# A change to a kernel

A Trainium2 kernel in raw Bass for eight cores. Each change is traced through the code before it is run; then its result is given, and at the end why.

## The inputs

From the reference program:

~~~python
kernel_name = 'mk_vit_tower_postln_d2_tok_img1024_r4_f86a9c'
~~~

The reference program's inputs, by name, type and shape, before any split over the cores:

~~~text
x: float32 [32, 3, 96, 96]
L0_tok_W: float32 [256, 768]
L0_tok_b: float32 [256]
L0_tok_cls_token: float32 [1, 1, 256]
L0_tok_pos_embedding: float32 [1, 37, 256]
L0_attn_q_heads: float32 [256, 256]
L0_attn_k_heads: float32 [256, 256]
L0_attn_v_heads: float32 [256, 256]
L0_attn_output_proj: float32 [256, 256]
L0_ffn_Wr: float32 [8, 256]
L0_ffn_We: float32 [8, 256, 256]
L1_attn_w_q: float32 [16, 64, 256]
L1_attn_w_k: float32 [16, 64, 256]
L1_attn_w_v: float32 [16, 64, 256]
L1_attn_w_o: float32 [1024, 256]
L1_ffn_w_gate: float32 [1024, 256]
L1_ffn_w_up: float32 [1024, 256]
L1_ffn_w_down: float32 [256, 1024]
~~~

## The kernel

This version passes the check below. Parts that the changes do not touch are left out, as marked.

~~~python
from contextlib import ExitStack
import numpy as np
import concourse.bass as bass
from concourse import mybir
F32 = mybir.dt.float32
F32R = mybir.dt.float32r
BF16 = mybir.dt.bfloat16
U32 = mybir.dt.uint32
ALU = mybir.AluOpType
ACT = mybir.ActivationFunctionType
AX = mybir.AxisListType
B, SIDE, PATCH, CH = 32, 96, 16, 3
CORES, PAIRS = 8, 2
PER_SIDE = SIDE // PATCH
S = PER_SIDE * PER_SIDE + 1
IMG = B // CORES // PAIRS
IMAGES = PAIRS * IMG
SLOT = 64
GT = SLOT * (IMG - 1) + S
T = IMAGES * S
TS = IMAGES * SLOT
D = 256
PD = CH * PATCH * PATCH
KP = PD // 128
KD = D // 128
# ... lines 26 to 31 left out
E = 8
CAP = int(S * 2 / E * 1.5) + 1
FF = 1024
KF = FF // 128
# ... lines 36 to 39 left out
WARM_NOPS = 60
WARM_Q = 4
WARM_NORM = 6
WARM_YS = 3
# ... lines 44 to 50 stand in the diff
PLACES = 32
TAKEN = 100.0
CHUNKS = (2, 2, 1, 1)
CHUNK_AT = tuple(sum(CHUNKS[:i]) for i in range(len(CHUNKS) + 1))
# ... lines 55 to 57 left out
C_PLACE = C_IOTA + E
C_WR = C_PLACE + CAP
C_ALL = C_WR + KD * E
X_CLS = KD * S
X_TOKB = X_CLS + KD
X_HALF = X_TOKB + KD
# ... lines 64 to 72 stand in the diff
    ("qk1", 6, 0), ("qk1", 7, 1), ("s1", 1, 2, 3), ("pt1", 0, 6, 7), ("v1", 2, 4), ("v1", 3, 5), ("ot1", 0, 0, 1),
    ("pt1", 1, 2, 3), ("wsum", 2, 4), ("y1t", 0, 6), ("y1t", 1, 7), ("ot1", 1, 4, 5), ("y1", 0, 6), ("y1", 1, 7),
    ("xqt", 0, 0), ("gu", 0, 1), ("gu", 1, 2), ("gu", 2, 3), ("gu", 3, 4), ("xqt", 1, 5),
    ("gu", 4, 0), ("gu", 6, 7), ("gu", 5, 1), ("gu", 7, 2), ("hqt", 0, 3), ("hqt", 1, 4), ("down", 0, 1), ("hqt", 2, 5), ("hqt", 3, 0),
    ("down", 1, 7))
BANKS_OF = {f[0:2]: f[2:] for f in FILLINGS}
KINDS = list(dict.fromkeys(f[0] for f in FILLINGS))
def vit_tower(nc, consts, xw, qk0w, v0w, o0w, we, qk1w, v1w, o1w, wg, wu, wd, out):
    ctx = ExitStack()
    with ctx:
        def sb(name, shape, dt=F32):
            return ctx.enter_context(nc.sbuf_tensor(name, shape, dt))
        def of_pairs(name, shape, dt=F32):
            return [sb(f"{name}_{g}", shape, dt) for g in range(PAIRS)]
        def sem(name):
            return ctx.enter_context(nc.semaphore(name))
        cst = sb("cst", [128, C_ALL])
        ident = cst[:, 0:128]
        mask_f = cst[0:GT, C_MASK:C_MASK + S]
        before_f = cst[0:GT, C_BEFORE:C_BEFORE + GT]
        iota = cst[0:GT, C_IOTA:C_IOTA + E]
        place_of = cst[0:GT, C_PLACE:C_PLACE + CAP]
        wr_t = cst[:, C_WR:C_WR + KD * E].rearrange("p (k e) -> p k e", k=KD)
# ... lines 96 to 98 left out
        ones = sb("ones", [128, 128])
# ... lines 100 to 124 left out
        we_raw = sb("we_raw", [128, KD * E * D])
        we_t = we_raw[:, :].rearrange("p (u k n) -> p u k n", u=E // 2, k=KD)
# ... lines 127 to 140 left out
        q0, k0_of = sb("q0", [128, KD, T]), sb("k0_of", [128, 2, KD, T])
        v0 = sb("v0", [128, IMAGES, HP, 2 * (D0 + 1)])
        p = [sb(f"p_{b}", [GT, 16, SLOT]) for b in range(2)]
        pt = sb("pt", [GT, 16, 2 * SLOT])
        nmax = [sb(f"nmax_{b}", [GT, 2, 8]) for b in range(2)]
        psums = [sb(f"psums_{b}", [GT, 16]) for b in range(2)]
        pshare = [sb(f"pshare_{b}", [GT, 16]) for b in range(2)]
        rsum = of_pairs("rsum", [GT, H])
# ... lines 149 to 155 stand in the diff
        xs = sb("xs", [128, PAIRS, KD, E, PLACES])
        ys = of_pairs("ys", [128, 2, D])
        top = sb("top", [GT, PAIRS, 8])
        top_at = sb("top_at", [GT, PAIRS, 8], U32)
        top_atf = sb("top_atf", [GT, PAIRS, 2])
        onehot = sb("onehot", [GT, PAIRS, 2, E])
        chosen = sb("chosen", [GT, PAIRS, E], BF16)
        gap = sb("gap", [GT, PAIRS])
        egap = sb("egap", [GT, PAIRS])
        esum = sb("esum", [GT, PAIRS])
        share = sb("share", [GT, PAIRS])
        gate1 = sb("gate1", [GT, PAIRS, E])
        gate2 = sb("gate2", [GT, PAIRS, E])
        gates = sb("gates", [GT, PAIRS, E])
        h3 = of_pairs("h3", [GT, D])
        h2 = of_pairs("h2", [GT, D])
        h2t = sb("h2t", [128, KD, TS])
        h2t_hi = of_pairs("h2t_hi", [128, KD, GT], F32R)
        h2t_lo = of_pairs("h2t_lo", [128, KD, GT], F32R)
        y1t = sb("y1t", [128, KD, IMAGES * SLOT])
        o1t = sb("o1t", [128, KO, IMAGES * SLOT])
        lack = of_pairs("lack", [GT, D])
        nh3 = of_pairs("nh3", [GT, D])
        cmax = of_pairs("cmax", [GT, 1])
        cmax127 = of_pairs("cmax127", [GT, 1])
        xstep = of_pairs("xstep", [GT, 1])
        xscale = of_pairs("xscale", [GT, 1])
        xstep2 = of_pairs("xstep2", [GT, 1])
        hstep = of_pairs("hstep", [GT, 1])
        hstep127 = of_pairs("hstep127", [GT, 1])
        hleast = of_pairs("hleast", [GT, 1])
        xqt = of_pairs("xqt", [128, KD, GT], BF16)
# ... lines 188 to 194 left out
        hmax = of_pairs("hmax", [GT, 1])
        hsize = of_pairs("hsize", [GT, 1])
        hscale = of_pairs("hscale", [GT, 1])
        ystep = of_pairs("ystep", [GT, 1])
        xgu = of_pairs("xgu", [GT, 1])
        yunit = of_pairs("yunit", [GT, 1])
        hqt = of_pairs("hqt", [128, KF, GT], BF16)
        res = of_pairs("res", [128, D])
        stats = of_pairs("stats", [GT, 4, 6])
        mv = of_pairs("mv", [GT, 4, 2])
        var_eps = of_pairs("var_eps", [GT, 4])
        rstd = of_pairs("rstd", [GT, 4])
# ... lines 207 to 213 stand in the diff
        v1w_hi_ready, v1w_lo_ready = sem("v1w_hi_ready"), sem("v1w_lo_ready")
        whole_h2t, h2t_ready = sem("whole_h2t"), sem("h2t_ready")
        o1t_ready = sem("o1t_ready")
        nmax_ready, p_exp = [sem("nmax0_ready"), sem("nmax1_ready")], [sem("p0_exp"), sem("p1_exp")]
# ... lines 218 to 223 left out
        ones_ready, ones_b_ready = sem("ones_ready"), sem("ones_b_ready")
# ... lines 225 to 227 left out
        winv_ready, gu_sq_ready, gu_size_ready = sem("winv_ready"), sem("gu_sq_ready"), sem("gu_size_ready")
        wround, wclip, wq_ready = sem("wround"), sem("wclip"), sem("wq_ready")
        rsum_ready = sem("rsum_ready")
        ln_stats = sem("ln_stats")
# ... lines 232 to 237 stand in the diff
        esum_ready, share_ready = sem("esum_ready"), sem("share_ready")
        gate1_ready, gate2_ready = sem("gate1_ready"), sem("gate2_ready")
        cmax_ready, cmax127_ready, xstep_ready, xscale_ready = sem("cmax_ready"), sem("cmax127_ready"), sem("xstep_ready"), sem("xscale_ready")
        hstep127_ready, hleast_ready = sem("hstep127_ready"), sem("hleast_ready")
# ... lines 242 to 249 left out
        def bank_of(kind, n=0):
            return banks[BANKS_OF[kind, n][0]]
        def half_banks(kind, n):
            b = BANKS_OF[kind, n][0]
# ... lines 254 to 256 left out
        def drained_when(kind, n):
            if kind == "k0":
                return drained[kind], 2
            if kind in ("v0", "xs"):
                return drained[kind], 2
            if kind == "ye":
# ... lines 263 to 270 stand in the diff
                return (relu_ready, hid_ready)[n % 2], n // 2 + 1
            if kind == "wsum":
                return wmean_ready, n + 1
            if kind == "ot1":
                return o1t_ready, 2 * n + 2
            return drained[kind], n + 1
        claimed = []
        holders = {i: [] for i in range(8)}
        def claim(pe, kind, n=0):
            want = FILLINGS[len(claimed)]
            assert want[0:2] == (kind, n), f"{kind} {n} out of order"
            claimed.append((kind, n))
            for held in dict.fromkeys(h for i in want[2:] for h in holders[i]):
                if held[0] in ("pt0", "pt1"):
                    pe.wait_ge(pt_even[int(held[0][2])], held[1] + 1)
                    pe.wait_ge(pt_odd[int(held[0][2])], held[1] + 1)
                else:
                    pe.wait_ge(*drained_when(*held))
            for i in want[2:]:
                holders[i] = [(kind, n)]
            return bank_of(kind, n)
# ... lines 292 to 300 left out
        def rows(ps, n, width=GT):
            return ps[:, 0:n * width].rearrange("p (k t) -> p k t", k=n)
# ... lines 303 to 312 left out
        def ot1_ps(b, a):
            return psum[:, BANKS_OF["ot1", b][a], 0:4 * PAIRS * S].rearrange("p (k g s) -> p k g s", k=4, s=S)
# ... lines 315 to 318 left out
        def _(sp):
            for i in range(len(CHUNKS)):
                c = slice(i and X_AT + CHUNK_AT[i] * (T + D), X_AT + CHUNK_AT[i + 1] * (T + D))
                sp.dma_start(space_xw[:, c], blocks(xw, 128 * c.start, c.stop - c.start)).then_inc(w_in[f"xw{i}"], 16)
            for i, kind in ((1, "k0"), (0, "q0")):
                c = slice(i * D, (i + 1) * D)
                sp.dma_start(qk0w_t[:, :, c], blocks(qk0w, 128 * KD * D * i, KD * D).rearrange("p (k n) -> p k n", k=KD)).then_inc(w_in[kind], 16)
            sp.dma_start(cst[:, :], consts).then_inc(w_in["const"], 16)
            sp.dma_start(v0w_t, v0w).then_inc(w_in["v0"], 16)
            sp.dma_start(o0w_t, o0w).then_inc(w_in["o0"], 16)
            sp.dma_start(v1w_raw, v1w).then_inc(w_in["v1"], 16)
            for j in range(4):
                c = slice(1024 * j, 1024 * j + 1024)
                sp.dma_start(we_raw[:, c], we[:, c]).then_inc(w_in[f"we{j}"], 16)
            sp.dma_start(ff_raw[0][:, :], wg).then_inc(w_in["gate"], 16)
            sp.dma_start(qk1w_t[:, :, 0:W1], qk1w[:, :, 0:W1]).then_inc(w_in["qk1a"], 16)
            sp.dma_start(ff_raw[1][:, :], wu).then_inc(w_in["up"], 16)
            sp.dma_start(qk1w_t[:, :, W1:], qk1w[:, :, W1:]).then_inc(w_in["qk1b"], 16)
            sp.dma_start(ff_raw[2][:, :], wd).then_inc(w_in["down"], 16)
            sp.dma_start(o1w_raw, o1w).then_inc(w_in["o1"], 16)
# ... lines 339 to 343 left out
        def _(pe):
            def mm(o, l, r, first=True, last=True):
                return nc.tensor.matmul(o, l, r, start=first, stop=last)
# ... lines 347 to 350 left out
            def flip(ps, src, blocks, size=128, id_=None, step=GT):
                for i in range(blocks):
                    last = nc.tensor.transpose(ps[0:size, i * step:i * step + GT], src[:, i * size:(i + 1) * size],
                                               (ident if id_ is None else id_)[0:GT, 0:GT])
                return last
            def keep_warm(n, bank):
                for _ in range(n):
                    mm(bank[:, :].rearrange("p (r n) -> p r n", r=4), ones_b[:, :], ones_b[:, :].unsqueeze(1).to_broadcast([128, 4, 128]))
# ... lines 359 to 363 left out
            def embed():
                ps = [claim(pe, "tok", m) for m in range(KD)]
                for i in range(len(CHUNKS)):
                    pe.wait_ge(w_in[f"xw{i}"], 16)
                    for m in range(KD):
                        for k in range(CHUNK_AT[i], CHUNK_AT[i + 1]):
                            last = mm(ps[m][:, 0:T], tokw_t[:, k, m * 128:(m + 1) * 128], x_in[:, k, :], k == 0, k == KP - 1)
                            if k == KP - 1:
                                last.then_inc(full["tok"], 1)
            def project0(kind, at):
                ps = claim(pe, kind)
                pe.wait_ge(w_in[kind], 16)
                for k in range(KD):
                    pe.wait_ge(drained["tok"], k + 1)
# ... lines 378 to 381 left out
                last.then_inc(full[kind], 1)
            def values0():
                ps = claim(pe, "v0")
                pe.wait_ge(w_in["v0"], 16)
# ... lines 386 to 391 left out
                last.then_inc(full["v0"], 1)
            def tile_of(kind, b, z, a, x, n):
                return psum[side(a), BANKS_OF[kind, b][z], x * S:(x + n) * S].rearrange("p (x s) -> p x s", s=S)
            def masks(layer, b):
                kind = f"s{layer}"
                claim(pe, kind, b)
                ps = half_banks(kind, b)
                for z in range(2):
                    mm(ps[:, z], ident_b[0:GT, 0:GT], mask_b[:, :].unsqueeze(1).to_broadcast([GT, 4 * PAIRS, S]), True, False)
            def scores0(b):
                if b == 0:
                    pe.wait_ge(drained["q0"], 1)
                    pe.wait_ge(drained["k0"], 2)
                for i in range(IMAGES):
                    for z in range(2):
                        r = slice(64 * b + 32 * z, 64 * b + 32 * z + 32)
                        for t in range(KD):
                            last = mm(tile_of("s0", b, z, t, 2 * i, 2), q0[r, t, image(0, i)], k0_of[r, :, t, image(0, i)], False, i == IMAGES - 1)
                last.then_inc(full["s0"], 1)
            def scores1(b):
                pe.wait_ge(drained["qk1"], 4 * b + 4)
                for n in range(IMAGES):
                    for i in range(4):
                        for z in range(2):
                            r = slice(64 * z, 64 * z + 64)
                            q, k = q1[r, 4 * b + i, image(0, n)], k1[r, 4 * b + i, image(0, n)]
                            last = mm(tile_of("s1", b, z, i % 2, i // 2 * IMAGES + n, 1), q, k.unsqueeze(1), False, n == IMAGES - 1 and i > 1)
                last.then_inc(full["s1"], 1)
            def p_flip(layer, b):
                kind = f"pt{layer}"
                claim(pe, kind, b)
# ... lines 423 to 427 left out
                for m in range(8):
                    last = nc.tensor.transpose(banks[BANKS_OF[kind, b][m // 4]][0:GT, m % 4 * GT:(m % 4 + 1) * GT], pairs_of[:, m, 0:GT],
                                               ident[0:GT, 0:GT])
                last.then_inc(full[kind], 1)
            def mix0(b, g):
                if b == 0:
                    claim(pe, "o0", g)
                ps = bank_of("o0", g)
                pe.wait_ge(drained["v0"], 2)
# ... lines 437 to 441 left out
                for n in range(4 * b, 4 * b + 4):
                    j, t = n // 2, n % 2
                    for a in range(IMG):
                        i = IMG * g + a
                        last = mm(ps[side(a, SLOT), n * w:(n + 1) * w], pt[:, 4 * j + i, side(t, SLOT)], v0[0:GT, i, n, :])
                if b == 1:
                    last.then_inc(full["o0"], 1)
            def out0_flip(g):
                ps = claim(pe, "t0", g)
                pe.wait_ge(drained["o0"], g + 1)
                flip(ps, o0[g], KD).then_inc(full["t0"], 1)
            def residual0(g):
                ps = claim(pe, "y0", g)
                for k in range(KD):
                    mm(ps[0:GT, k * 128:(k + 1) * 128], h0t[:, k, tokens(g)], ident, k == 0, False)
            def out0(g):
                pe.wait_ge(w_in["o0"], 16)
                pe.wait_ge(drained["t0"], g + 1)
# ... lines 460 to 480 stand in the diff
                pe.wait_ge(chosen_ready, 1)
                mm(ps[0:GT, 0:PAIRS * E], before_b[:, :], chosen[:, :, :].rearrange("p g e -> p (g e)")).then_inc(full["place"], 1)
# ... lines 483 to 488 stand in the diff
                            c = (KD * g + k) * SLOTS
                            last = mm(psum[:, BANKS_OF["xs", 0][a], c:c + SLOTS], h1[g][side(a), k * 128:(k + 1) * 128], slot_of[side(a), g, :, :])
                last.then_inc(full["xs"], 1)
            def spread_flip(g):
                ps = claim(pe, "gt", g)
                pe.wait_ge(spread_ready, IMG)
                flip(ps, spread[:, g, :, :].rearrange("p e x -> p (e x)"), 2).then_inc(full["gt"], 1)
            def experts(g, u):
                ps = claim(pe, "ye", g) if u == 0 else bank_of("ye", g)
                if g == 0:
                    pe.wait_ge(drained["xs"], 2)
                for k in range(KD):
                    for z in range(4):
                        e = 4 * u + z
                        if g == 0:
                            pe.wait_ge(w_in[f"we{e // 2}"], 16)
                        last = mm(ps[PLACES * z:PLACES * z + PLACES, u * D:(u + 1) * D], xs[:, g, k, e, :],
                                  we_t[:, e // 2, k, e % 2 * D:(e % 2 + 1) * D], k == 0, k == KD - 1)
                if u == 1:
                    last.then_inc(full["ye"], 1)
            def combine(g):
                pe.wait_ge(drained["gt"], g + 1)
                pe.wait_ge(ys_ready[g], 1)
                for u in range(2):
                    last = mm(bank_of("acc", g)[0:GT, 0:D], spread_t[g][:, u, :], ys[g][:, u, :], False, u == 1)
                last.then_inc(full["acc"], 1)
            def h2_flip(g):
                ps = claim(pe, "h2t", g)
                pe.wait_ge(h2_ready, g + 1)
                flip(ps, h2[g], KD).then_inc(full["h2t"], 1)
            def values1(g, u):
                ps = claim(pe, "v1", 2 * g + u)
# ... lines 521 to 528 left out
            def project1(f):
                ps = claim(pe, "qk1", f)
                pe.wait_ge(w_in["qk1a" if f < 4 else "qk1b"], 16)
                if f == 0:
                    pe.wait_ge(whole_h2t, PAIRS)
                for m in range(2):
                    for k in range(KD):
                        c = (2 * f + m) * 128
                        last = mm(ps[:, m * T:(m + 1) * T].rearrange("p (i s) -> p i s", s=S), qk1w_t[:, k, c:c + 128],
                                  packed(h2t[:, k, :]), k == 0, k == KD - 1)
                last.then_inc(full["qk1"], 1)
            def mix1(b):
                claim(pe, "ot1", b)
                pe.wait_ge(pt_even[1], b + 1)
                pe.wait_ge(pt_odd[1], b + 1)
                for g in range(PAIRS):
                    pe.wait_ge(drained["v1"], 2 * g + b + 1)
                    for i in range(4):
                        for z in range(2):
                            for a in range(IMG):
# ... lines 549 to 551 left out
                                last = mm(psum[64 * y:64 * y + 64, BANKS_OF["ot1", b][a], c:c + S], v1[g][side(a), D1 * h:D1 * h + D1],
                                          pt[side(a), 8 * b + PAIRS * k + g, side(y)])
                last.then_inc(full["ot1"], 1)
            def out1(m, start, stop):
                if start == 0:
                    claim(pe, "y1t", m)
                    pe.wait_ge(w_in["o1"], 16)
                pe.wait_ge(o1t_ready, 2 * (start // 4) + 2)
                ps = bank_of("y1t", m)[:, 0:T].rearrange("p (i s) -> p i s", s=S)
                for k in range(start, stop):
                    last = mm(ps, o1w_t[:, k, m * 128:(m + 1) * 128], packed(o1t[:, k, :]), k == 0, k == KO - 1)
                if stop == KO:
                    last.then_inc(full["y1t"], 1)
            def y1_flip(g):
                ps = claim(pe, "y1", g)
                pe.wait_ge(drained["y1t"], KD)
                for m in range(KD):
                    last = nc.tensor.transpose(ps[0:GT, m * 128:(m + 1) * 128], y1t[:, m, tokens(g)], ident)
                last.then_inc(full["y1"], 1)
            def xr_flip(g):
                ps = claim(pe, "xqt", g)
                if g == 0:
                    keep_warm(WARM_FFN, ps)
                pe.wait_ge(xr_ready, g + 1)
                flip(ps, xr[g], KD).then_inc(full["xqt"], 1)
            def gate_up(g, u):
                ps = claim(pe, "gu", 4 * g + u)
# ... lines 579 to 582 left out
                for k in range(KD):
                    last = mm(ps[0:GT, :], xqt[g][:, k, :], w[:, k, (u // 2) * 512:(u // 2) * 512 + 512], k == 0, k == KD - 1)
                last.then_inc(full["gu"], 1)
            def hidr_flip(g, u):
                ps = claim(pe, "hqt", 2 * g + u)
# ... lines 588 to 591 left out
                flip(ps, hidr[g][:, 512 * u:512 * u + 512], 4).then_inc(full["hqt"], 1)
            def down(g):
                ps = claim(pe, "down", g)
                pe.wait_ge(wq_ready, 3)
                for k in range(KF):
                    if k % 4 == 0:
                        pe.wait_ge(*drained_when("hqt", 2 * g + k // 4))
                    last = mm(ps[0:GT, 0:D], hqt[g][:, k, :], down_q[:, k, :], k == 0, k == KF - 1)
                last.then_inc(full["down"], 1)
            def sum_sizes(i):
                ps = claim(pe, "wsum", i)
                pe.wait_ge(ones_ready, 1)
                pe.wait_ge(wabs_ready, 2 * i + 2)
                for half in range(2):
                    last = mm(ps[:, 0:1], ones[:, :], wabs[:, 2 * i + half:2 * i + half + 1], half == 0, half == 1)
                last.then_inc(full["wsum"], 1)
# ... lines 608 to 610 left out
            keep_warm(WARM_Q, banks[7])
            project0("k0", D)
            project0("q0", 0)
            pe.wait_ge(tables_ready, 7)
            masks(0, 0)
            masks(0, 1)
# ... lines 617 to 622 stand in the diff
            mix0(0, 1)
            mix0(1, 0)
            mix0(1, 1)
            residual0(0)
            out0_flip(0)
            residual0(1)
# ... lines 629 to 641 stand in the diff
            spread_flip(0)
            spread_flip(1)
            experts(1, 0)
            combine(0)
            experts(1, 1)
            keep_warm(WARM_YS, bank_of("gt"))
# ... lines 648 to 650 left out
            keep_warm(WARM_HT, bank_of("gt", 1))
# ... lines 652 to 682 left out
            keep_warm(8, banks[6])
            hidr_flip(0, 0)
            keep_warm(2, banks[6])
            hidr_flip(0, 1)
            keep_warm(2, banks[6])
# ... lines 688 to 692 left out
        def _(act):
            def copy(o, i, scale=1.0):
                return nc.scalar.activation(o, i, ACT.Copy, scale=scale)
            def keep_q0():
                act.wait_ge(full["q0"], 1)
                copy(q0[:, :, :], rows(bank_of("q0"), KD, T), D0 ** -0.5).then_inc(drained["q0"], 1)
            def keep_v0(t):
                act.wait_ge(full["v0"], 1)
                act.wait_ge(v0_ones, 1)
                r = side(t, SLOT)
                copy(v0[r, :, :, t * (D0 + 1):t * (D0 + 1) + D0],
                     bank_of("v0")[r, :].rearrange("p (i h d) -> p i h d", i=IMAGES, h=HP)).then_inc(drained["v0"], 1)
            def exponentials(layer, b):
                act.wait_ge(drained[f"s{layer}"], b + 1)
                nc.scalar.activation(p[b][:, :, 0:S], p[b][:, :, 0:S], ACT.Exp).then_inc(p_exp[layer], 1)
            def keep_pt(layer, b):
                act.wait_ge(full[f"pt{layer}"], b + 1)
                copy(pt_of(b, 0), pt_ps(layer, b, 0)).then_inc(pt_even[layer], 1)
# ... lines 711 to 719 stand in the diff
                copy(xs_of(0), xs_ps(0)).then_inc(drained["xs"], 1)
            def keep_spread(g):
                act.wait_ge(full["gt"], g + 1)
                copy(spread_t[g][:, :, :], rows(bank_of("gt", g), 2)).then_inc(drained["gt"], 1)
            def keep_ys(g):
                act.wait_ge(full["ye"], g + 1)
                copy(ys[g][:, :, :], bank_of("ye", g).rearrange("p (u d) -> p u d", u=2)).then_inc(ys_ready[g], 1)
            def keep_h2t(g):
                act.wait_ge(full["h2t"], g + 1)
                ps = rows(bank_of("h2t", g), KD)
                copy(h2t[:, :, tokens(g)], ps).then_inc(whole_h2t, 1)
                copy(h2t_hi[g][:, :, :], ps).then_inc(drained["h2t"], 1)
            def keep_qk1(f):
                act.wait_ge(full["qk1"], f + 1)
                b = f // 2
                copy((q1, k1)[f % 2][:, 2 * b:2 * b + 2, :], rows(bank_of("qk1", f), 2, T),
                     D1 ** -0.5 if f % 2 == 0 else 1.0).then_inc(drained["qk1"], 1)
            def keep_v1(g, u):
                act.wait_ge(full["v1"], 2 * g + u + 1)
                ps = bank_of("v1", 2 * g + u)
                copy(v1[g][:, 512 * u:512 * u + 512], ps[0:GT, :]).then_inc(drained["v1"], 1)
            def keep_o1t(b):
                act.wait_ge(full["ot1"], b + 1)
                act.wait_ge(rest_ready, 4)
                copy(o1t_of(b, 0), ot1_ps(b, 0)).then_inc(o1t_ready, 1)
            def v1w_high(j):
                act.wait_ge(w_in["v1"], 16)
                c = slice(1024 * j, 1024 * j + 1024)
# ... lines 748 to 754 stand in the diff
                nc.scalar.activation(wq[:, i, c], ff_raw[i][:, c], ACT.Abs,
                                     accum_out=wabs[:, 2 * i + half:2 * i + half + 1]).then_inc(wabs_ready, 1)
            def ternary_round(i, half):
                act.wait_ge(winv_ready, i + 1)
                x = ff_raw[i][:, 1024 * half:1024 * half + 1024]
                nc.scalar.activation(x, x, ACT.Identity, scale=winv[:, i:i + 1], bias=magic_t[:, :]).then_inc(wround, 1)
            def relu_gate(g, half):
                act.wait_ge(full["gu"], 4 * g + GU_ORDER[g].index(2 * half) + 1)
                nc.scalar.activation(relu[g][:, half, :], bank_of("gu", 4 * g + 2 * half)[0:GT, :], ACT.Relu).then_inc(relu_ready, 1)
# ... lines 764 to 766 left out
            def round_h(g, half):
# ... lines 768 to 770 left out
                nc.scalar.activation(hidr[g][:, c], hid[g][:, half, :], ACT.Identity, scale=hscale[g][:, :],
                                     bias=magic_t[0:GT, :]).then_inc(hidr_ready, 1)
            def lack_of(g):
                act.wait_ge(ln_var, 4 + g + 1)
                nc.scalar.activation(lack[g][:, :], bank_of("y1", g)[0:GT, 0:D], ACT.Identity, scale=-1.0,
                                     bias=mv[g][:, 2, 0:1]).then_inc(drained["y1"], 1)
            def scale_lack(g):
                act.wait_ge(drained["y1"], g + 1)
                act.wait_ge(ln_rstd, 4 + g + 1)
                copy(nh3[g][:, :], lack[g][:, :], rstd[g][:, 2:3]).then_inc(nh3_ready, 1)
            def keep_h3(g):
                act.wait_ge(nh3_ready, g + 1)
                copy(h3[g][:, :], nh3[g][:, :], -1.0).then_inc(h3_ready, 1)
            def keep_hqt(g, u):
                act.wait_ge(full["hqt"], 2 * g + u + 1)
                nc.scalar.activation(hqt[g][:, 4 * u:4 * u + 4, :], rows(bank_of("hqt", 2 * g + u), 4), ACT.Identity,
                                     bias=nmagic_t[:, :]).then_inc(hqt_ready, 1)
            act.wait_ge(ones_ready, 1)
            nc.scalar.activation(spare[:, :], ones[:, 0:1], ACT.Exp)
            act.wait_ge(tables_ready, 7)
            keep_q0()
            exponentials(0, 0)
            keep_v0(0)
            exponentials(0, 1)
            keep_pt(0, 0)
            keep_pt(0, 1)
# ... lines 797 to 804 stand in the diff
            size_sum(0, 0)
            keep_ys(0)
            keep_spread(0)
            keep_spread(1)
            size_sum(0, 1)
# ... lines 810 to 861 left out
        def _(dve):
            def keep_h0t():
                for k in range(KD):
                    dve.wait_ge(full["tok"], k + 1)
                    nc.vector.tensor_tensor(packed(h0t[:, k, :]), bank_of("tok", k)[:, 0:T].rearrange("p (i s) -> p i s", s=S),
                                            pos_t[:, k:k + 1, :].to_broadcast([128, IMAGES, S]), ALU.add).then_inc(drained["tok"], 1)
            def keep_k0_of(par):
                dve.wait_ge(full["k0"], 1)
                nc.vector.tensor_scalar(k0_of[:, par, :, :], rows(bank_of("k0"), KD, T), half_of[:, par:par + 1], None,
                                        ALU.mult).then_inc(drained["k0"], 1)
            def keep_v0(t):
                dve.wait_ge(full["v0"], 1)
                r = side(t, SLOT)
                nc.vector.tensor_copy(v0[r, :, :, t * (D0 + 1):t * (D0 + 1) + D0],
                                      bank_of("v0")[r, :].rearrange("p (i h d) -> p i h d", i=IMAGES, h=HP)).then_inc(drained["v0"], 1)
            def row_max(layer, b):
# ... lines 878 to 880 left out
                nc.vector.tensor_tensor(score_rows(b), half_banks(f"s{layer}", b),
                                        nmax[b][:, :, :].unsqueeze(3).to_broadcast([GT, 2, 8, S]), ALU.add).then_inc(drained[f"s{layer}"], 1)
# ... lines 883 to 885 left out
            def share_rows(b):
                dve.wait_ge(p_exp[1], b + 1)
                nc.vector.tensor_reduce(psums[b][:, :], p[b][:, :, 0:S], AX.X, ALU.add).then_inc(psums_ready, 1)
# ... lines 889 to 891 left out
                nc.vector.tensor_tensor(p[b][:, :, 0:S], p[b][:, :, 0:S], pshare[b][:, :].unsqueeze(2).to_broadcast([GT, 16, S]),
                                        ALU.mult).then_inc(p_shared, 1)
            def normalise0(g):
                dve.wait_ge(full["o0"], g + 1)
                ps = bank_of("o0", g)[0:GT, 0:H * (D0 + 1)].rearrange("p (h d) -> p h d", h=H)
                nc.vector.reciprocal(rsum[g][:, :], ps[:, :, D0]).then_inc(rsum_ready, 1)
                dve.wait_ge(rsum_ready, g + 1)
                nc.vector.tensor_tensor(o0[g][:, :].rearrange("p (h d) -> p h d", h=H), ps[:, :, 0:D0],
                                        rsum[g][:, :].unsqueeze(2).to_broadcast([GT, H, D0]), ALU.mult).then_inc(drained["o0"], 1)
            def variance(g, i, src):
                nc.vector.bn_stats(stats[g][:, i, :], src).then_inc(ln_stats, 1)
                dve.wait_ge(ln_stats, 2 * i + g + 1)
                dve.nop(nofuse=True)
                nc.vector.bn_aggr(mv[g][:, i, :], stats[g][:, i, :]).then_inc(ln_var, 1)
                shifted(g, i)
            def shifted(g, i):
                dve.wait_ge(ln_var, 2 * i + g + 1)
                dve.nop(nofuse=True)
                nc.vector.tensor_scalar(var_eps[g][:, i:i + 1], mv[g][:, i, 1:2], EPS, None, ALU.add).then_inc(ln_shift, 1)
            def standardise(g, i, dst, src):
                dve.wait_ge(ln_var, 2 * i + g + 1)
# ... lines 913 to 922 stand in the diff
            def h2t_low(g):
                dve.wait_ge(drained["h2t"], g + 1)
                nc.vector.tensor_tensor(h2t_lo[g][:, :, :], h2t[:, :, tokens(g)], h2t_hi[g][:, :, :].bitcast(F32),
                                        ALU.subtract).then_inc(h2t_ready, 1)
# ... lines 927 to 930 left out
            def keep_o1t(b):
                dve.wait_ge(full["ot1"], b + 1)
                nc.vector.tensor_copy(o1t_of(b, 1), ot1_ps(b, 1)).then_inc(o1t_ready, 1)
            def choose_top(g):
                dve.wait_ge(full["logit"], g + 1)
                dve.nop(nofuse=True)
                nc.vector.max(top[:, g, :], bank_of("logit", g)[0:GT, 0:E]).then_inc(top_ready, 1)
            def choose_places(g):
                dve.wait_ge(top_ready, g + 1)
                dve.nop(nofuse=True)
                nc.vector.max_index(top_at[:, g, :], top[:, g, :], bank_of("logit", g)[0:GT, 0:E]).then_inc(drained["logit"], 1)
            def choose_rows():
                nc.vector.tensor_tensor(gap[:, :], top[:, :, 1], top[:, :, 0], ALU.subtract).then_inc(gap_ready, 1)
                dve.wait_ge(drained["logit"], PAIRS)
                nc.vector.tensor_copy(top_atf[:, :, :], top_at[:, :, 0:2]).then_inc(atf_ready, 1)
                dve.wait_ge(atf_ready, 1)
                nc.vector.tensor_tensor(onehot[:, :, :, :], iota.unsqueeze(1).unsqueeze(1).to_broadcast([GT, PAIRS, 2, E]),
                                        top_atf[:, :, :].unsqueeze(3).to_broadcast([GT, PAIRS, 2, E]), ALU.is_equal).then_inc(onehot_ready, 1)
                dve.wait_ge(onehot_ready, 1)
                nc.vector.tensor_tensor(chosen[:, :, :], onehot[:, :, 0, :], onehot[:, :, 1, :], ALU.add).then_inc(chosen_ready, 1)
# ... lines 951 to 957 stand in the diff
                nc.vector.reciprocal(share[:, :], esum[:, :]).then_inc(share_ready, 1)
                dve.wait_ge(gate1_ready, 1)
                nc.vector.tensor_tensor(gate2[:, :, :], gate1[:, :, :], onehot[:, :, 0, :], ALU.add).then_inc(gate1_ready, 1)
                dve.wait_ge(share_ready, 1)
                dve.wait_ge(gate1_ready, 2)
                nc.vector.tensor_tensor(gates[:, :, :], gate2[:, :, :], over_experts(share), ALU.mult).then_inc(gate2_ready, 1)
            def slots():
                dve.wait_ge(full["place"], 1)
                place = bank_of("place")[0:GT, 0:PAIRS * E].rearrange("p (g e) -> p g e", g=PAIRS)
                nc.vector.tensor_tensor(slot_of[:, :, :, :], place.unsqueeze(3).to_broadcast([GT, PAIRS, E, CAP]),
                                        place_of.unsqueeze(1).unsqueeze(1).to_broadcast([GT, PAIRS, E, CAP]), ALU.is_equal).then_inc(drained["place"], 1)
            def spread_gates():
                dve.wait_ge(gate2_ready, 1)
                dve.wait_ge(drained["place"], 1)
                dve.wait_ge(rest_ready, 1)
                for a in range(IMG):
                    nc.vector.tensor_tensor(spread[side(a), :, :, CAP * a:CAP * a + CAP], slot_of[side(a), :, :, :],
                                            gates[side(a), :, :].unsqueeze(3).to_broadcast([S, PAIRS, E, CAP]), ALU.mult).then_inc(spread_ready, 1)
            def norm1_front(g):
                dve.wait_ge(full["acc"], g + 1)
                variance(g, 1, bank_of("acc", g)[0:GT, 0:D])
            def norm1_back(g):
                standardise(g, 1, h2[g][:, :], bank_of("acc", g)[0:GT, 0:D]).then_inc(h2_ready, 1)
            def keep_y1t(m):
# ... lines 982 to 984 left out
                nc.vector.tensor_tensor(packed(y1t[:, m, :]), bank_of("y1t", m)[:, 0:T].rearrange("p (i s) -> p i s", s=S),
                                        packed(h2t[:, m, :]), ALU.add).then_inc(drained["y1t"], 1)
            def norm2_stats(g):
                dve.wait_ge(full["y1"], g + 1)
                nc.vector.bn_stats(stats[g][:, 2, :], bank_of("y1", g)[0:GT, 0:D]).then_inc(ln_stats, 1)
            def norm2_var(g):
                dve.wait_ge(ln_stats, 4 + g + 1)
                dve.nop(nofuse=True)
                nc.vector.bn_aggr(mv[g][:, 2, :], stats[g][:, 2, :]).then_inc(ln_var, 1)
                shifted(g, 2)
            def norm2_size(g):
# ... lines 996 to 998 left out
                nc.vector.tensor_scalar(cmax127[g][:, :], cmax[g][:, :], -1.0 / 127.0, None, ALU.mult).then_inc(cmax127_ready, 1)
            def norm2_back(g):
                dve.wait_ge(ln_rstd, 4 + g + 1)
                dve.wait_ge(cmax127_ready, g + 1)
                nc.vector.tensor_scalar(xstep[g][:, :], cmax127[g][:, :], rstd[g][:, 2:3], -EPS / 127.0, ALU.mult, ALU.min).then_inc(xstep_ready, 1)
                dve.wait_ge(xstep_ready, g + 1)
                nc.vector.reciprocal(xscale[g][:, :], xstep[g][:, :]).then_inc(xscale_ready, 1)
            def round_x(g):
                dve.wait_ge(xscale_ready, g + 1)
                dve.wait_ge(nh3_ready, g + 1)
                nc.vector.tensor_scalar(xr[g], nh3[g][:, :], xscale[g][:, :], ROUND, ALU.mult, ALU.add).then_inc(xr_ready, 1)
            def keep_xqt(g):
                dve.wait_ge(full["xqt"], g + 1)
                nc.vector.tensor_scalar(xqt[g][:, :, :], rows(bank_of("xqt", g), KD), ROUND, 127.0, ALU.subtract, ALU.min).then_inc(drained["xqt"], 1)
            def hidden(g, half):
                dve.wait_ge(full["gu"], 4 * g + GU_ORDER[g].index(2 * half + 1) + 1)
                dve.wait_ge(relu2_ready, 2 * g + half + 1)
                nc.vector.tensor_tensor(hid[g][:, half, :], relu[g][:, half, :], bank_of("gu", 4 * g + 2 * half + 1)[0:GT, :], ALU.mult).then_inc(hid_ready, 1)
# ... lines 1017 to 1020 left out
            def h_scale(g):
                dve.wait_ge(hmax_ready, g + 1)
                dve.wait_ge(hleast_ready, g + 1)
                nc.vector.tensor_scalar(hsize[g][:, :], hmax[g][:, :], 1.0 / 127.0, hleast[g][:, :], ALU.mult, ALU.max).then_inc(hsize_ready, 1)
                dve.wait_ge(hsize_ready, g + 1)
                nc.vector.reciprocal(hscale[g][:, :], hsize[g][:, :]).then_inc(hscale_ready, 1)
            def round_h(g, half):
                dve.wait_ge(hscale_ready, g + 1)
                c = slice(half * 512, half * 512 + 512)
                nc.vector.tensor_scalar(hidr[g][:, c], hid[g][:, half, :], hscale[g][:, :], ROUND, ALU.mult, ALU.add).then_inc(hidr_ready_v, 1)
            def keep_hqt(g, u):
                dve.wait_ge(full["hqt"], 2 * g + u + 1)
                nc.vector.tensor_scalar(hqt[g][:, 4 * u:4 * u + 4, :], rows(bank_of("hqt", 2 * g + u), 4), ROUND, 127.0,
                                        ALU.subtract, ALU.min).then_inc(hqt_ready_v, 1)
            def norm3_sum(g):
# ... lines 1036 to 1038 left out
                nc.vector.scalar_tensor_tensor(z2[g], bank_of("down", g)[0:GT, 0:D], ystep[g][:, :], h3[g][:, :],
                                               ALU.mult, ALU.add).then_inc(drained["down"], 1)
# ... lines 1041 to 1043 left out
            def norm3_var(g):
                dve.wait_ge(ln_stats, 6 + g + 1)
                dve.nop(nofuse=True)
                nc.vector.bn_aggr(mv[g][:, 3, :], stats[g][:, 3, :]).then_inc(ln_var, 1)
                shifted(g, 3)
            def norm3_back(g):
                standardise(g, 3, res[g][0:GT, :], z2[g]).then_inc(out_ready, 1)
            def ternary_mean(i):
                dve.wait_ge(full["wsum"], i + 1)
                nc.vector.tensor_scalar(wmean[:, i:i + 1], bank_of("wsum", i)[:, 0:1], 1.0 / (D * FF), EPS, ALU.mult, ALU.max).then_inc(wmean_ready, 1)
# ... lines 1054 to 1056 left out
            def gu_sizes():
                dve.wait_ge(wmean_ready, 2)
                nc.vector.tensor_tensor(gu_sq[:, :], wmean[:, 0:1], wmean[:, 0:1], ALU.mult).then_inc(gu_sq_ready, 1)
                dve.wait_ge(gu_sq_ready, 1)
                nc.vector.tensor_scalar(gu_size[:, :], gu_sq[:, :], wmean[:, 1:2], -1.0, ALU.mult, ALU.mult).then_inc(gu_size_ready, 1)
# ... lines 1062 to 1073 left out
            for t in range(KD):
                c = t * (D0 + 1) + D0
                nc.vector.memset(v0[side(t), :, :, c:c + 1], 1.0).then_inc(v0_ones, 1)
            dve.wait_ge(w_in["xw0"], 16)
            for k in range(KD):
                nc.vector.tensor_scalar(pos_t[:, k, 1:S], pos_t[:, k, 1:S], tokb_t[:, k:k + 1], None, ALU.add).then_inc(pos_ready, 1)
                nc.vector.tensor_scalar(pos_t[:, k, 0:1], pos_t[:, k, 0:1], cls_t[:, k:k + 1], None, ALU.add).then_inc(pos_ready, 1)
            dve.wait_ge(pos_ready, 2 * KD)
            keep_h0t()
            dve.wait_ge(w_in["const"], 16)
            nc.vector.tensor_copy(ident_b[:, :], ident).then_inc(tables_ready, 1)
# ... lines 1085 to 1089 left out
            row_max(0, 0)
            row_max(0, 1)
            keep_pt(0, 0)
            keep_v0(1)
# ... lines 1094 to 1106 stand in the diff
            gate_sums()
            keep_xs()
            spread_gates()
            v1w_low(0)
# ... lines 1111 to 1168 left out
        def _(pool):
            def deviation(g, i):
                pool.wait_ge(ln_shift, 2 * i + g + 1)
                pool.nop(nofuse=True)
                nc.gpsimd.tensor_tensor(rstd[g][:, i:i + 1], var_eps[g][:, i:i + 1], mhalf[0:GT, :], ALU.pow).then_inc(ln_rstd, 1)
            def h_steps(g):
# ... lines 1175 to 1183 left out
                nc.gpsimd.tensor_scalar(hstep127[g][:, :], hstep[g][:, :], 127.0 / EPS, None, ALU.mult).then_inc(hstep127_ready, 1)
# ... lines 1185 to 1187 left out
            def y_step(g):
                pool.wait_ge(hsize_ready, g + 1)
                pool.wait_ge(yunit_ready, g + 1)
                nc.gpsimd.tensor_tensor(ystep[g][:, :], hsize[g][:, :], yunit[g][:, :], ALU.mult).then_inc(ystep_ready, 1)
            nc.gpsimd.memset(ones[:, :], 1.0).then_inc(ones_ready, 1)
            nc.gpsimd.memset(h0t[:, :, :].rearrange("p k (i s) -> p (k i) s", s=SLOT)[:, :, S:SLOT], 0.0).then_inc(gaps_ready, 1)
            nc.gpsimd.memset(v0[:, :, :, :], 0.0).then_inc(v0_ones, 1)
# ... lines 1195 to 1219 left out
def kernel(**inputs):
# ... lines 1221 to 1223 left out
    def rows(w, k):
        return np.ascontiguousarray(w.reshape(k, 128, -1).transpose(1, 0, 2))
# ... lines 1226 to 1285 left out
~~~

## The check

Each version is built for the chip and then run in the instruction-level simulator with its race detector on. The run must end, and the outputs must be finite and agree with the reference within bounds. A version can fail by a data race, a semaphore race, a deadlock, NaN or inf, wrong values, a read of memory that it has not written, or a refusal by the build. The simulator fills memory that was never written with NaN and refuses most reads of bytes that still belong to an earlier tile.

## Change 1, to the kernel above

~~~diff
--- before.py
+++ after.py
@@ -44,7 +44,7 @@
 WARM_HT = 2
 WARM_FFN = 11
 WARM_ROUTE = 3
-WARM_FLIP = 2
+WARM_FLIP = (0, 2)
 HP = H // 2
 SLOTS = E * CAP
 ROWS = IMG * CAP
@@ -64,9 +64,9 @@
 X_AT = X_HALF + 2
 GU_ORDER = ((0, 1, 2, 3), (0, 2, 1, 3))
 FILLINGS = (
-    ("tok", 0, 0), ("tok", 1, 1), ("k0", 0, 3), ("q0", 0, 2), ("s0", 0, 4, 5), ("s0", 1, 6, 7), ("v0", 0, 0),
+    ("tok", 0, 0), ("tok", 1, 1), ("k0", 0, 3), ("q0", 0, 2), ("s0", 0, 4, 5), ("s0", 1, 6, 7), ("v0", 0, 0), ("wr", 0, 1),
     ("pt0", 0, 2, 3), ("pt0", 1, 4, 5), ("o0", 0, 7), ("o0", 1, 0), ("y0", 0, 1), ("t0", 0, 2), ("y0", 1, 6), ("t0", 1, 3),
-    ("h1t", 0, 4), ("h1t", 1, 5), ("logit", 0, 7), ("logit", 1, 0), ("acc", 0, 2), ("acc", 1, 3), ("place", 0, 1),
+    ("y0t", 0, 4), ("y0t", 1, 5), ("logit", 0, 7), ("logit", 1, 0), ("acc", 0, 2), ("place", 0, 1), ("acc", 1, 3),
     ("xs", 0, 4, 5), ("ye", 0, 6), ("gt", 0, 0), ("gt", 1, 1), ("ye", 1, 7),
     ("h2t", 0, 6), ("wsum", 0, 4), ("v1", 0, 7), ("h2t", 1, 5), ("v1", 1, 0),
     ("qk1", 0, 4), ("qk1", 1, 1), ("qk1", 2, 2), ("qk1", 3, 3), ("s1", 0, 6, 7), ("wsum", 1, 0), ("qk1", 4, 5), ("qk1", 5, 4),
@@ -149,7 +149,10 @@
         o0 = of_pairs("o0", [GT, D])
         o0t = of_pairs("o0t", [128, KD, GT])
         h1 = of_pairs("h1", [GT, D])
-        h1t = of_pairs("h1t", [128, KD, GT])
+        y0 = of_pairs("y0", [GT, D])
+        y0t = of_pairs("y0t", [128, KD, GT])
+        wr_even = sb("wr_even", [128, KD, E])
+        nshift = of_pairs("nshift", [GT, 1])
         slot_of = sb("slot_of", [GT, PAIRS, E, CAP])
         spread = sb("spread", [GT, PAIRS, E, PLACES])
         spread_t = of_pairs("spread_t", [128, 2, GT])
@@ -207,7 +210,7 @@
         psum = ctx.enter_context(nc.psum_tensor("psum", [128, 8, 512], F32))
         banks = [psum[:, i, :] for i in range(8)]
         full = {k: sem("full_" + k) for k in KINDS}
-        drained = {k: sem("drained_" + k) for k in KINDS if k not in ("y0", "gu", "wsum", "acc", "ot1", "pt0", "pt1", "ye", "hqt")}
+        drained = {k: sem("drained_" + k) for k in KINDS if k not in ("y0", "gu", "wsum", "acc", "ot1", "pt0", "pt1", "ye", "hqt", "wr")}
         gaps_ready, rest_ready = sem("gaps_ready"), sem("rest_ready")
         w_in = {k: sem("in_" + k) for k in
                 ["xw0", "xw1", "xw2", "xw3", "const", "q0", "k0", "v0", "o0", "we0", "we1", "we2", "we3", "qk1a", "qk1b", "v1", "o1", "gate", "up", "down"]}
@@ -232,6 +235,7 @@
         ln_var = sem("ln_var")
         ln_shift = sem("ln_shift")
         ln_rstd = sem("ln_rstd")
+        wr_ready, y0_ready, nshift_ready = sem("wr_ready"), sem("y0_ready"), sem("nshift_ready")
         h1_ready, h2_ready, h3_ready, out_ready = sem("h1_ready"), sem("h2_ready"), sem("h3_ready"), sem("out_ready")
         top_ready, atf_ready = sem("top_ready"), sem("atf_ready")
         onehot_ready, chosen_ready, gap_ready, egap_ready = sem("onehot_ready"), sem("chosen_ready"), sem("gap_ready"), sem("egap_ready")
@@ -263,8 +267,10 @@
                 return ys_ready[n], 1
             if kind == "hqt":
                 return (hqt_ready_v, 1) if n == 3 else (hqt_ready, n + 1)
+            if kind == "wr":
+                return wr_ready, KD
             if kind == "y0":
-                return h1_ready, n + 1
+                return y0_ready, n + 1
             if kind == "acc":
                 return h2_ready, n + 1
             if kind == "gu":
@@ -460,21 +466,29 @@
                 for k in range(KD):
                     last = mm(bank_of("y0", g)[0:GT, 0:D], o0t[g][:, k, :], o0w_t[:, k, :], False, k == KD - 1)
                 last.then_inc(full["y0"], 1)
-            def h1_flip(g):
-                ps = claim(pe, "h1t", g)
-                keep_warm((WARM_NORM, WARM_FLIP)[g], ps)
-                pe.wait_ge(h1_ready, g + 1)
-                flip(ps, h1[g], KD).then_inc(full["h1t"], 1)
+            def sum_wr():
+                ps = claim(pe, "wr")
+                pe.wait_ge(w_in["const"], 16)
+                pe.wait_ge(ones_ready, 1)
+                for k in range(KD):
+                    last = mm(ps[:, 0:E], ones[:, :], wr_t[:, k, :], k == 0, k == KD - 1)
+                last.then_inc(full["wr"], 1)
+            def y0_flip(g):
+                ps = claim(pe, "y0t", g)
+                keep_warm(WARM_FLIP[g], ps)
+                pe.wait_ge(y0_ready, g + 1)
+                flip(ps, y0[g], KD).then_inc(full["y0t"], 1)
             def route(g):
                 ps = claim(pe, "logit", g)
-                pe.wait_ge(drained["h1t"], g + 1)
+                pe.wait_ge(drained["y0t"], g + 1)
+                pe.wait_ge(wr_ready, KD)
                 for k in range(KD):
-                    last = mm(ps[0:GT, 0:E], h1t[g][:, k, :], wr_t[:, k, :], k == 0, k == KD - 1)
+                    last = mm(ps[0:GT, 0:E], y0t[g][:, k, :], wr_even[:, k, :], k == 0, k == KD - 1)
                 last.then_inc(full["logit"], 1)
             def residual_moe(g):
                 ps = claim(pe, "acc", g)
-                for k in range(KD):
-                    mm(ps[0:GT, k * 128:(k + 1) * 128], h1t[g][:, k, :], ident, k == 0, False)
+                pe.wait_ge(h1_ready, g + 1)
+                mm(ps[0:GT, 0:D], ident[0:GT, 0:GT], h1[g][:, :], True, False)
             def places():
                 ps = claim(pe, "place")
                 keep_warm(WARM_ROUTE, ps)
@@ -483,6 +497,7 @@
             def dispatch():
                 claim(pe, "xs")
                 pe.wait_ge(drained["place"], 1)
+                pe.wait_ge(h1_ready, PAIRS)
                 for g in range(PAIRS):
                     for k in range(KD):
                         for a in range(IMG):
@@ -617,6 +632,7 @@
             scores0(0)
             scores0(1)
             values0()
+            sum_wr()
             p_flip(0, 0)
             p_flip(0, 1)
             mix0(0, 0)
@@ -629,13 +645,13 @@
             out0_flip(1)
             out0(0)
             out0(1)
-            h1_flip(0)
-            h1_flip(1)
+            y0_flip(0)
+            y0_flip(1)
             route(0)
             route(1)
             residual_moe(0)
+            places()
             residual_moe(1)
-            places()
             dispatch()
             experts(0, 0)
             experts(0, 1)
@@ -711,9 +727,16 @@
             def keep_o0t(g):
                 act.wait_ge(full["t0"], g + 1)
                 copy(o0t[g][:, :, :], rows(bank_of("t0", g), KD)).then_inc(drained["t0"], 1)
-            def keep_h1t(g):
-                act.wait_ge(full["h1t"], g + 1)
-                copy(h1t[g][:, :, :], rows(bank_of("h1t", g), KD)).then_inc(drained["h1t"], 1)
+            def keep_y0(g):
+                act.wait_ge(full["y0"], g + 1)
+                copy(y0[g][:, :], bank_of("y0", g)[0:GT, 0:D]).then_inc(y0_ready, 1)
+            def keep_y0t(g):
+                act.wait_ge(full["y0t"], g + 1)
+                copy(y0t[g][:, :, :], rows(bank_of("y0t", g), KD)).then_inc(drained["y0t"], 1)
+            def keep_h1(g):
+                act.wait_ge(nshift_ready, g + 1)
+                nc.scalar.activation(h1[g][:, :], y0[g][:, :], ACT.Identity, scale=rstd[g][:, 0:1],
+                                     bias=nshift[g][:, :]).then_inc(h1_ready, 1)
             def keep_xs():
                 act.wait_ge(full["xs"], 1)
                 act.wait_ge(rest_ready, 2)
@@ -748,7 +771,9 @@
                 copy(v1w_part[0][:, c], v1w_raw[:, c]).then_inc(v1w_hi_ready, 1)
             def gap_exp():
                 act.wait_ge(gap_ready, 1)
-                nc.scalar.activation(egap[:, :], gap[:, :], ACT.Exp).then_inc(egap_ready, 1)
+                for g in range(PAIRS):
+                    act.wait_ge(ln_rstd, g + 1)
+                    nc.scalar.activation(egap[:, g:g + 1], gap[:, g:g + 1], ACT.Exp, scale=rstd[g][:, 0:1]).then_inc(egap_ready, 1)
             def size_sum(i, half):
                 act.wait_ge(w_in[("gate", "up", "down")[i]], 16)
                 c = slice(1024 * half, 1024 * half + 1024)
@@ -797,8 +822,12 @@
             keep_o0t(0)
             keep_o0t(1)
             v1w_high(0)
-            keep_h1t(0)
-            keep_h1t(1)
+            keep_y0(0)
+            keep_y0(1)
+            keep_y0t(0)
+            keep_y0t(1)
+            keep_h1(0)
+            keep_h1(1)
             gap_exp()
             v1w_high(1)
             keep_xs()
@@ -913,10 +942,16 @@
                 dve.wait_ge(ln_rstd, 2 * i + g + 1)
                 return nc.vector.tensor_scalar(dst, src, mv[g][:, i, 0:1], rstd[g][:, i:i + 1], ALU.subtract, ALU.mult)
             def norm0_front(g):
-                dve.wait_ge(full["y0"], g + 1)
-                variance(g, 0, bank_of("y0", g)[0:GT, 0:D])
+                dve.wait_ge(y0_ready, g + 1)
+                variance(g, 0, y0[g][:, :])
             def norm0_back(g):
-                standardise(g, 0, h1[g][:, :], bank_of("y0", g)[0:GT, 0:D]).then_inc(h1_ready, 1)
+                dve.wait_ge(ln_rstd, g + 1)
+                nc.vector.tensor_scalar(nshift[g][:, :], mv[g][:, 0, 0:1], rstd[g][:, 0:1], -1.0, ALU.mult, ALU.mult).then_inc(nshift_ready, 1)
+            def centre_wr():
+                dve.wait_ge(full["wr"], 1)
+                for k in range(KD):
+                    nc.vector.scalar_tensor_tensor(wr_even[:, k, :], bank_of("wr")[:, 0:E], -1.0 / D, wr_t[:, k, :],
+                                                   ALU.mult, ALU.add).then_inc(wr_ready, 1)
             def keep_xs():
                 dve.wait_ge(full["xs"], 1)
                 nc.vector.tensor_copy(xs_of(1), xs_ps(1)).then_inc(drained["xs"], 1)
@@ -951,7 +986,7 @@
             def gate_sums():
                 def over_experts(x):
                     return x[:, :].unsqueeze(2).to_broadcast([GT, PAIRS, E])
-                dve.wait_ge(egap_ready, 1)
+                dve.wait_ge(egap_ready, PAIRS)
                 nc.vector.tensor_scalar(esum[:, :], egap[:, :], 1.0, None, ALU.add).then_inc(esum_ready, 1)
                 nc.vector.tensor_tensor(gate1[:, :, :], onehot[:, :, 1, :], over_experts(egap), ALU.mult).then_inc(gate1_ready, 1)
                 dve.wait_ge(esum_ready, 1)
@@ -1094,13 +1129,14 @@
             keep_pt(0, 1)
             normalise0(0)
             normalise0(1)
+            centre_wr()
             norm0_front(0)
             norm0_front(1)
             norm0_back(0)
-            norm0_back(1)
             choose_top(0)
             choose_places(0)
             choose_top(1)
+            norm0_back(1)
             choose_places(1)
             choose_rows()
             slots()
~~~

### Trace

1. The diff, hunk by hunk.
- `WARM_FLIP` becomes `(0, 2)`.
- `FILLINGS`: `wr` on bank 1 after `v0`; `h1t` becomes `y0t` (banks 4, 5); `place` moves between `acc 0` and `acc 1`.
- Buffers: `h1t` goes; `y0`, `y0t`, `wr_even`, `nshift` come.
- Semaphores: no `drained["wr"]`; new `wr_ready`, `y0_ready`, `nshift_ready`; `drained_when` maps `wr` and `y0` to the new ones.
- PE: `sum_wr`, `y0_flip`, changed `route`, `residual_moe`, a new wait in `dispatch`, `places()` moved earlier.
- ACT: `keep_y0`, `keep_y0t`, `keep_h1`, and `gap_exp` per pair.
- DVE: `norm0_front` reads `y0`; `norm0_back` makes `nshift`; `centre_wr`; `norm0_back(1)` moves behind `choose_top(1)`; `gate_sums` waits for `PAIRS`.

2. Does each claim match `FILLINGS`? PE order is `values0` (v0), `sum_wr` (wr), pt0 0, pt0 1, `mix0(0,0)` (o0 0), `mix0(0,1)` (o0 1), y0 0, t0 0, y0 1, t0 1, y0t 0, y0t 1, logit 0, logit 1, acc 0, place, acc 1, xs, ye 0. The tuple lists exactly this, so the assert holds.

3. Bank holders. `wr` takes bank 1 from `tok 1` and waits `drained["tok"]` >= 2. `y0 0` takes bank 1 from `wr` and waits `wr_ready` >= 2. `y0 1` takes bank 6 from s0 1. `y0t` takes 4 and 5 from pt0 1, waiting both even and odd drains. `acc 0` takes bank 2 from t0 0, `acc 1` takes 3 from t0 1. `place` takes bank 1 from y0 0 and waits `y0_ready` >= 1. xs takes 4, 5 and waits `drained["y0t"]` 1 and 2. ye 0 takes bank 6 from y0 1 and waits `y0_ready` >= 2.
Is `y0_ready` enough, with DVE formerly reading that bank? `variance(g, 0, y0[g][:, :])` now reads SBUF, and only `keep_y0` reads the bank. Closed by `copy(y0[g][:, :], bank_of("y0", g)[0:GT, 0:D]).then_inc(y0_ready, 1)`.

4. Is bank 1 safe during `centre_wr`? It waits `full["wr"]`, reads `bank_of("wr")[:, 0:E]` for k = 0, 1 and raises `wr_ready` to 2. PE cannot write y0 0 before that. Operands: one PSUM input, one SBUF input, an immediate, an SBUF output. The Trainium skill's PSUM page permits one PSUM tensor input for VectorE. `wr_t` lies in `cst`, for which DVE has already waited at `w_in["const"]`. `sum_wr` waits `w_in["const"]` and `ones_ready`, so both operands are written.

5. Can the early bank reuse deadlock? PE stops at `residual0(0)` for `wr_ready` 2. DVE reaches `centre_wr` after `normalise0(1)`, which needs `full["o0"]` = 2, raised by `mix0(1, 1)` ahead of `residual0(0)`. The cycle does not exist.

6. Later chain. PE `out0(0)`, `out0(1)` give `full["y0"]` 1, 2, needing only `keep_o0t`. ACT `keep_y0(0)`, `keep_y0(1)` raise `y0_ready` to 2. PE flips; ACT `keep_y0t(0)`, `keep_y0t(1)`; PE routes both. DVE: both fronts, `norm0_back(0)` after `ln_rstd` 1, `choose_top(0)`, `choose_places(0)`, `choose_top(1)` after `full["logit"]` 2, then `norm0_back(1)`. ACT `keep_h1(0)` needs `nshift_ready` 1, `keep_h1(1)` needs 2; neither gates a route. PE `residual_moe(0)` needs `h1_ready` 1, `places` needs `chosen_ready`, for which DVE needs nothing further from PE, and `residual_moe(1)` needs `h1_ready` 2. `gap_exp` waits `gap_ready` from the first line of `choose_rows`; `gate_sums` waits `egap_ready` 2, with two increments. All waits are met.

7. `keep_h1` reads `y0`, `rstd` and `nshift`, waiting only `nshift_ready`. Is the same-engine read of `y0` ordered? The copy raises `y0_ready`; DVE waits `y0_ready` >= g + 1 before `bn_stats`, and the `nshift` instruction is issued behind that wait. `nshift_ready` therefore implies the copy has completed. For `rstd`, DVE waits `ln_rstd` >= g + 1 before the same instruction. For `mv`, `norm0_back` dropped the `ln_var` wait, yet `shifted(g, 0)` already did `dve.wait_ge(ln_var, 2 * i + g + 1)` on DVE. Ordered.

8. Semaphore meanings. `y0_ready` and `h1_ready` are raised only by ACT, whose queue the Trainium skill's PSUM page calls strict FIFO; value 1 means pair 0. `nshift_ready` and `wr_ready` come only from DVE, and `wr_ready` is awaited only at its full 2. `gap_exp` reads `rstd[g]` after `ln_rstd` >= g + 1; that semaphore's visible increment is in Pool's `deviation`, and the formula counts pair 0 then pair 1 for i = 0. DVE's own waits already depend on that count. `top` is safe for `gap`: `choose_places(1)` waited `top_ready` 2.

9. Values. `ones.T @ wr_t` summed over k = 0, 1 gives each expert's sum over 256 rows in all partitions. `wr_even = -sum/256 + wr`, so `y0 · wr_even = (y0 - mean) · wr`. The old logit is this times `rstd`, which is positive, so the two top experts are unchanged except at rounding ties. `gap` is unscaled, and `Exp` with `scale=rstd[g][:, 0:1]` restores the old exponent. No other visible use of the logits' magnitude exists: `max_index` matches unscaled `top` in the same unscaled bank.
`nshift = mean * rstd * -1`, and `rstd*y0 + nshift` equals the old `h1`.

10. `residual_moe`: S = 37, IMG = 2, GT = 101. The matmul `ident[0:GT, 0:GT]` by `h1[g]` yields 101 x 256 in one bank with start True; `combine` adds with start False. Only that bank's first matmul clears bits; `places` clears bank 1. Contraction is now over rows, so would a NaN in gap rows 37..63 spread to other rows? `mix0` writes 64 rows for a = 0 through `side(a, SLOT)`, `masks` writes all GT score rows, `gaps_ready` zeroes `h0t` gaps, and `EPS` is added before the power. These rows are written. The mask's gap values and the `pt` initialisation are in omitted lines. The visible `places` matmul likewise contracts over all GT rows of `chosen`, and any NaN on the way would itself be flagged. No fault is shown.

11. Operands and space. The `rstd` scale with a per-partition bias on `Identity` takes SBUF `[101, 1]` operands, which the ScalarE page allows as pointer operands. `nshift` uses a pointer scalar and an immediate, the pointer scalar at start partition 0. `route` reads fp32 `y0t` and `wr_even` after `drained["y0t"]` and `wr_ready` 2. `dispatch` reads `h1` after `h1_ready` 2. Growth is two 1 KiB rows plus 72 bytes; the total cannot be formed. `keep_warm(0, ps)` emits nothing; `keep_warm(2, ps)` writes bank 5 after its claim, then the flip overwrites the region that is read. Whether omitted lines still name `h1t` is not visible.

12. Weighing: no wait lacks its increment, every bank changes hands behind a drain, and the algebra is exact apart from rounding. The riskiest new access is `keep_h1` reading `y0` and `rstd` on ACT, closed by `act.wait_ge(nshift_ready, g + 1)` through DVE's waits on `y0_ready` and `ln_rstd`. The residual risks are a near-tie in routing and an omitted line. The forecast is a pass.

Verdict before the run: it passes the check (chance of passing: 86 in 100).

### Result

The version passed the check. It also gave the right result on a Trainium2 chip.

## Why change 1 passed

A near version failed with a data race:

~~~text
PsumBankConflict: PSUM bank conflict (core 0): Activation READ(psum) and the earlier DVE READ(psum) both use PSUM bank 1, partitions 0-31, and nothing orders them: the earlier instruction is DVE instruction #33 and engine Activation is only synchronized with DVE instructions through #32.
Prior Instruction I-1167 : DVE BNStats wait:S[full_y0]>=1 out=[dt.float32@stats_0_set:[[24, 101], [1, 6]]] in=[dt.float32@psum_set+512:[[4096, 101], [1, 256]]]  update:S[ln_stats]++1
[cut]
~~~

From that version to this one:

~~~diff
--- before.py
+++ after.py
@@ -271,5 +271,5 @@
                 return wr_ready, KD
             if kind == "y0":
-                return h1_ready, n + 1
+                return y0_ready, n + 1
             if kind == "acc":
                 return h2_ready, n + 1
@@ -736,5 +736,5 @@
             def keep_h1(g):
                 act.wait_ge(nshift_ready, g + 1)
-                nc.scalar.activation(h1[g][:, :], bank_of("y0", g)[0:GT, 0:D], ACT.Identity, scale=rstd[g][:, 0:1],
+                nc.scalar.activation(h1[g][:, :], y0[g][:, :], ACT.Identity, scale=rstd[g][:, 0:1],
                                      bias=nshift[g][:, :]).then_inc(h1_ready, 1)
             def keep_xs():
@@ -822,4 +822,5 @@
             keep_o0t(0)
             keep_o0t(1)
+            v1w_high(0)
             keep_y0(0)
             keep_y0(1)
@@ -829,5 +830,4 @@
             keep_h1(1)
             gap_exp()
-            v1w_high(0)
             v1w_high(1)
             keep_xs()
@@ -943,6 +943,6 @@
                 return nc.vector.tensor_scalar(dst, src, mv[g][:, i, 0:1], rstd[g][:, i:i + 1], ALU.subtract, ALU.mult)
             def norm0_front(g):
-                dve.wait_ge(full["y0"], g + 1)
-                variance(g, 0, bank_of("y0", g)[0:GT, 0:D])
+                dve.wait_ge(y0_ready, g + 1)
+                variance(g, 0, y0[g][:, :])
             def norm0_back(g):
                 dve.wait_ge(ln_rstd, g + 1)
@@ -1134,8 +1134,8 @@
             norm0_front(1)
             norm0_back(0)
-            norm0_back(1)
             choose_top(0)
             choose_places(0)
             choose_top(1)
+            norm0_back(1)
             choose_places(1)
             choose_rows()
~~~

The easiest place to break is the residual bank. `keep_y0` on ACT reads `bank_of("y0", g)`. The statistics on DVE need the same values, and in the near version `full["y0"]` releases both engines at once.

The rule comes from the message and the Trainium skill's PSUM page: two engines may not touch one bank and quadrant unordered, even when both only read. The right version keeps this with `dve.wait_ge(y0_ready, g + 1)` and `variance(g, 0, y0[g][:, :])`: DVE waits for the copy and reads SBUF.

The near version had `dve.wait_ge(full["y0"], g + 1)` and a PSUM source. Its message shows exactly that: `BNStats wait:S[full_y0]>=1`, reading `psum_set+512`, which is bank 1 (`("y0", 0, 1)`), in instruction #33, while Activation is synchronized only through #32. The Activation reader is not named. It is likely `keep_y0(0)`, because the near `keep_h1` waited `nshift_ready`, which follows the statistics.

`keep_h1` also moved to `y0[g]`. With no PSUM reader left after the copy, `return y0_ready, n + 1` is a sound release for `place` on bank 1 and `ye` on bank 6.

The trace in hindsight. The forecast was right. Step 3 decided it: only `keep_y0` reads the bank, and DVE reads SBUF.

False in step 6: "needing only `keep_o0t`". `out0` also has `pe.wait_ge(w_in["o0"], 16)`, and the claim of pair 0's bank, made earlier in `residual0(0)`, waits `wr_ready` at 2. Neither blocks.

Step 12 ranks `keep_h1` as the riskiest access, but the near run broke on the `BNStats` read of the bank.

Recounted and right: GT = 101, growth of 2048 + 72 bytes, all bank holders.

Steps 10 and 11 left omitted lines open: the mask's gap values, the initial `pt`, the space total and any remaining `h1t`. The passing build and run settle these for the check. The near-tie in routing showed no harm on the tested inputs.

To carry over. When a change adds an ACT copy out of a PSUM bank and quadrant that DVE also reads, check that the two reads are ordered or that DVE reads the SBUF copy. Before releasing the bank on the copy's semaphore, check that no later reader still names the bank.
